# A change to a kernel

A Trainium2 kernel in Tile for eight cores. Each change is traced through the code before it is run; then its result is given, and at the end why.

## The inputs

From the reference program:

~~~python
kernel_name = 'mk_early_fusion_d1_tok_img1024_r4_3e199c'
~~~

The reference program's inputs, by name, type and shape, before any split over the cores:

~~~text
x: bfloat16 [32, 3, 96, 96]
txt: bfloat16 [32, 128, 256]
L0_tok_W_lin: bfloat16 [256, 768]
L0_tok_b_lin: bfloat16 [256]
L0_tok_class_token: bfloat16 [1, 1, 256]
L0_tok_position_embeddings: bfloat16 [1, 37, 256]
L0_attn_Wq: bfloat16 [256, 256]
L0_attn_bq: bfloat16 [256]
L0_attn_Wk: bfloat16 [256, 256]
L0_attn_bk: bfloat16 [256]
L0_attn_Wv: bfloat16 [256, 256]
L0_attn_bv: bfloat16 [256]
L0_attn_Wp: bfloat16 [256, 256]
L0_attn_bp: bfloat16 [256]
L0_ffn_norm_weight: bfloat16 [256]
L0_ffn_router_w: bfloat16 [8, 256]
L0_ffn_router_b: bfloat16 [8]
L0_ffn_fc1_w: bfloat16 [8, 1024, 256]
L0_ffn_fc1_b: bfloat16 [8, 1024]
L0_ffn_fc2_w: bfloat16 [8, 256, 1024]
L0_ffn_fc2_b: bfloat16 [8, 256]
~~~

## The kernel

This version passes the check below. Parts that the changes do not touch are left out, as marked.

~~~python
import ml_dtypes
import numpy as np
from concourse import bass, mybir
from concourse.kernels.custom_comms.mesh import (
    tile_mesh_allgather_device,
    tile_mesh_alltoall_device,
)
DBG = False
dt = mybir.dt
BF, F32, F16 = dt.bfloat16, dt.float32, dt.float16
ACT = mybir.ActivationFunctionType
ALU = mybir.AluOpType
AX = mybir.AxisListType
RG = [list(range(8))]
NEG = -1e30
CAP = 660
SLOT = 64
NI = [128, 128, 101, 128, 128, 101]
STEPS = [8.0, 0.5, 2.0**-5, 2.0**-9, 2.0**-13, 2.0**-17]
def input_shard_spec():
    s = ("core_a", "core_b", "hbm")
    return {
        "x": (s, None, None, None),
        "txt": (s, None, None),
        "L0_ffn_fc1_w": (s, None, None),
        "L0_ffn_fc1_b": (s, None),
        "L0_ffn_fc2_w": (s, None, None),
    }
def _key_pos():
    k = np.arange(126)
    return 4 * (k // 3) + k % 3
class _Pack:
    def __init__(self):
        self.cols, self.parts, self.n = {}, [], 0
    def add(self, name, a):
        full = np.zeros((128, a.shape[1]), np.float32)
        full[: a.shape[0]] = a
        self.cols[name] = (self.n, a.shape[0], a.shape[1])
        self.parts.append(full)
        self.n += a.shape[1]
    def array(self, np_dt):
        return np.concatenate(self.parts, 1).astype(np_dt)
def _constants():
    kp = _key_pos()
    q = np.arange(128)
    cb = _Pack()
    mq = np.where(kp[None, :] <= (37 + q)[:, None], 0.0, NEG)
    mq[:, kp > 164] = NEG
    cb.add("maskq", mq)
    cb.add("maskt", mq.T)
    mqi = np.zeros((128, 28))
    mti = np.full((128, 37), NEG)
    n = np.arange(37)
    blk = np.where(kp[None, :28] <= n[:, None], 0.0, NEG)
    for b2 in range(2):
        mqi[64 * b2 : 64 * b2 + 37] = blk
    for b in range(4):
        mti[32 * b : 32 * b + 28] = blk.T
    cb.add("maskqi", mqi)
    cb.add("maskti", mti)
    cb.add("tri", (q[:, None] <= q[None, :]) * 1.0)
    cb.add("ones", np.ones((128, 128)))
    ca = _Pack()
    ca.add("ident", np.eye(128))
    sel = np.zeros((2, 101))
    sel[0, [0, 64]] = 1
    sel[1, 1:37] = 1
# ... lines 68 to 70 left out
    ch.add("iota", np.tile(np.arange(SLOT) + 1.0, (128, 1)))
    p = np.arange(128)
    ch.add("d16", (p[:, None] % 16 == np.arange(16)[None, :]) * 1.0)
    s_p, r_p = p // 16, p % 16
    s = np.arange(8)
    lt = s_p[:, None] < s[None, :]
    dq = np.where(r_p[:, None] == 0, lt * 1.0, 0.0) + np.where(
        r_p[:, None] == 1, np.where(lt, 0.0, 1.0), 0.0
    )
    ch.add("dq", dq)
    cf = _Pack()
    cf.add("identf", np.eye(128))
    off = (r_p + 1.0)[:, None]
    cf.add("thr0", -128.0 + off * STEPS[0])
# ... lines 85 to 88 left out
    row = (p % 64 < 37) * 1.0
    me = ((p // 16) % 2 == 0) * 1.0
    cf.add("me", np.stack([me, 1 - me], 1))
    j = np.zeros((128, 6))
    j[:, 2::3] = np.where(row > 0, 0.0, NEG)[:, None]
    cf.add("junk", j)
    return ca, cb, ch, cf
def kernel(tc, ins, outs):
    nc = tc.nc
    out = outs[0]
    V, A, G, T, SP = nc.vector, nc.scalar, nc.gpsimd, nc.tensor, nc.sync
    ca, cb, ch, cf = _constants()
    d_ca = nc.inline_tensor(ca.array(ml_dtypes.bfloat16), name="c_a")
    d_cb = nc.inline_tensor(cb.array(ml_dtypes.bfloat16), name="c_bf")
    d_ch = nc.inline_tensor(ch.array(np.float16), name="c_h")
    d_cf = nc.inline_tensor(cf.array(np.float32), name="c_f")
    ctr = [0]
    def ti(b):
        return 3 * (b // 2) + b % 2
    def im(i):
        return 3 * i + 2
    def dbg(name, ap):
        if DBG:
            d = nc.dram_tensor("dbg_" + name, list(ap.shape), ap.dtype)
            SP.dma_start(out=d[:], in_=ap)
    import contextlib
    st = contextlib.ExitStack()
    with st:
        P = st.enter_context(tc.sbuf_pool(name="main", bufs=1))
        W = st.enter_context(tc.sbuf_pool(name="work", bufs=3))
        early = contextlib.ExitStack()
        EP = early.enter_context(tc.sbuf_pool(name="early", bufs=1))
        def tile(shape, d, name):
            return P.tile(shape, d, name=name)
        def etile(shape, d, name):
            return EP.tile(shape, d, name=name)
        def wtile(shape, d, tag, bufs=None):
            ctr[0] += 1
            kw = {} if bufs is None else {"bufs": bufs}
            return W.tile(shape, d, name=f"{tag}_{ctr[0]}", tag=tag, **kw)
        xh = etile([96, 2, 3, 192], BF, "xh")
        def load_x(eng, b):
            src = ins["x"][b].rearrange("c (h two) w -> h c (two w)", two=2)
            eng.dma_start(out=xh[(b % 2) * 48 : (b % 2) * 48 + 48, b // 2], in_=src)
# ... lines 133 to 139 left out
        def load_w(eng, t, n):
            eng.dma_start(out=t[:], in_=ins["L0_attn_" + n][:].rearrange("(k p) d -> p k d", p=128))
        A.dma_start(out=wl[:], in_=ins["L0_tok_W_lin"][:].rearrange("(k p) f -> p k f", p=128))
        load_x(SP, 0)
        load_x(SP, 1)
        A.dma_start(out=cat[:], in_=d_ca[:])
# ... lines 146 to 150 left out
        load_w(SP, wq, "Wq")
        def CB(name):
            p_, t_ = (ca, cat) if name in ca.cols else (cb, cbt)
            o, p, n = p_.cols[name]
            return t_[0:p, o : o + n]
        def CH(name):
            o, p, n = ch.cols[name]
            return cht[0:p, o : o + n]
        def CF(name):
            o, p, n = cf.cols[name]
            return cft[0:p, o : o + n]
        ident = CB("ident")
        ones = CB("ones")
        mnegs = tile([128, 6, 4, 32], BF, "mnegs")
# ... lines 165 to 173 left out
        G.dma_start(out=clsb[0:1, :], in_=ins["L0_tok_class_token"][0])
        G.dma_start(out=clsb[1:2, :], in_=ins["L0_tok_b_lin"][:].unsqueeze(0))
# ... lines 176 to 189 left out
        nwb = etile([128, 256], BF, "nwb")
        SP.dma_start(out=nwb[:], in_=ins["L0_ffn_norm_weight"][:].unsqueeze(0).to_broadcast([128, 256]))
        rb = tile([1, 8], BF, "rb")
        SP.dma_start(out=rb[:], in_=ins["L0_ffn_router_b"][:].unsqueeze(0))
        SP.dma_start(out=cht[:], in_=d_ch[:])
        b2t = tile([8, 256], BF, "b2")
# ... lines 196 to 198 left out
        XT = [etile([96, 8, 128], BF, f"XT{i}") for i in range(2)]
# ... lines 200 to 202 left out
        WT = etile([96, 8, 256], BF, "WT")
# ... lines 204 to 214 left out
        res = tile([128, 6, 256], F32, "res")
        qT = tile([128, 2, 4, 168], BF, "qT")
        kE = tile([128, 2, 4, 126], BF, "kE")
        kO = tile([128, 2, 4, 126], BF, "kO")
# ... lines 219 to 221 left out
        G.memset(vI[:, :, 16:17], 1.0)
        G.memset(mnegs[:], 0.0)
        PTi = tile([128, 4, 4, 37], BF, "PTi")
        yn = tile([128, 6, 256], BF, "yn")
        G.memset(yn[:, 2:6:3, :], 0.0)
# ... lines 227 to 237 left out
        V.memset(mv2[:], 1.0)
        r2 = tile([128, 6], F32, "r2")
        with tc.psum_pool(name="ps", bufs=3) as PS:
            def ps(d=F32, tag=None):
                ctr[0] += 1
                if tag is None:
                    tag = "TMSTMS"[ctr[0] % 6]
                return PS.tile(
                    [128, 512 if d == F32 else 1024], d, name=f"ps{ctr[0]}", tag=tag, bufs={"S": 2, "T": 2, "M": 4}[tag]
                )
            t = ps()
            for i in range(9):
                T.matmul(t[:], wrm[:, 0:128], wrm[:], start=True, stop=True)
            def src_of(i):
                return (txt[:, 2 * (i // 3) + i % 3, :], 128) if i % 3 < 2 else (himg[0:101, i // 3, :], 101)
            def ln_stats(i, src, n, mvt):
                s6 = wtile([128, 6], F32, "s6", bufs=6)
                V.bn_stats(s6[0:n, :], src)
                V.bn_aggr(mvt[0:n, i, :], s6[0:n, :])
            def part(a, sl):
                return a.rearrange("p (h i) -> p h i", i=3)[:, :, sl]
            def ln1(grp, sl):
                for i in grp:
                    s, n = src_of(i)
                    ln_stats(i, s, n, mv)
                V.tensor_scalar(part(rstd[:], sl), part(mv[:, :, 1], sl), 1e-5, None, op0=ALU.add)
                A.activation(part(rstd[:], sl), part(rstd[:], sl), ACT.Ln)
                A.activation(part(rstd[:], sl), part(rstd[:], sl), ACT.Exp, scale=-0.5)
                for i in grp:
                    s, n = src_of(i)
                    V.tensor_scalar(
                        xn[0:n, i, :], s, mv[0:n, i, 0:1], rstd[0:n, i : i + 1], op0=ALU.subtract, op1=ALU.mult
                    )
# ... lines 271 to 282 left out
            for g in range(2):
                t = ps(BF)
                tv = t[0:96, :].rearrange("p (y d) -> p y d", y=4)
                for y in range(4):
                    yy = 4 * g + y
                    for k in range(2):
                        T.transpose(
                            tv[:, y, 128 * k : 128 * k + 128],
                            wlr[:, k, yy].rearrange("p c m -> p (c m)"),
                            ident,
                        )
                if g == 0:
                    V.tensor_copy(WT[:, 0:4, :], tv)
                else:
                    A.copy(WT[:, 4:8, :], tv)
            for i in range(2):
                t = ps(BF)
                tv = t[0:96, 0:576].rearrange("p (w m) -> p w m", w=6)
                for w in range(6):
                    T.transpose(tv[:, w, :], xr[:, i, w].rearrange("p c y m -> p (c y m)"), ident[0:96, 0:96])
                for b2 in range(2):
                    dst = XT[i][:, :, 64 * b2 + 1 : 64 * b2 + 37].rearrange("p y (h w) -> p w h y", w=6)
# ... lines 305 to 323 left out
            def xn_transpose(i):
                t = ps(BF)
                n = NI[i]
                for c in range(2):
                    T.transpose(t[:, c * 128 : c * 128 + n], xn[0:n, i, c * 128 : c * 128 + 128], ident[0:n, 0:n])
                return t[:, 0:256].rearrange("p (c m) -> p c m", c=2)
            def project(lo, hi, klo, khi):
                n, nk = hi - lo, khi - klo
                for cc in range(2):
                    sl = slice(cc * 128, cc * 128 + 128)
                    t = ps()
                    for k in range(2):
                        T.matmul(t[:, 0 : 4 * nk], wk[:, k, sl], xkT[:, k, :, klo:khi], start=(k == 0), stop=(k == 1))
                    tv = t[:, 0 : 4 * nk].rearrange("p (b m) -> p b m", b=4)
                    V.tensor_scalar(
# ... lines 339 to 344 left out
                    for k in range(2):
                        T.matmul(t[:, 0 : 4 * n], wq[:, k, sl], xnT[:, k, :, lo:hi], start=(k == 0), stop=(k == 1))
                    A.activation(
                        qT[:, cc, :, lo:hi],
                        t[:, 0 : 4 * n].rearrange("p (b m) -> p b m", b=4),
                        ACT.Identity,
                        bias=bqs[:, cc : cc + 1],
                        scale=0.25,
                    )
            ln1((0, 1, 3, 4), slice(0, 2))
            for i in (0, 1, 3, 4):
                A.copy(xnT[:, :, 2 * (i // 3) + i % 3, 37:165], xn_transpose(i))
# ... lines 357 to 360 left out
            )
            ln1((2, 5), slice(2, 3))
            for i in (2, 5):
                b0 = 2 * (i // 3)
                dst = xnT[:, :, b0 : b0 + 2, 0:37]
                src = xn_transpose(i).rearrange("p c (b m) -> p c b m", b=2)[:, :, :, 0:37]
                if i == 2:
                    V.tensor_copy(dst, src)
                else:
                    A.copy(dst, src)
            V.tensor_copy(
# ... lines 372 to 377 left out
            def values():
                for b in range(4):
                    t = ps(tag="T")
                    for k in range(2):
                        T.matmul(t[0:126, 0:256], xkT[:, k, b, :], wv[:, k, :], start=(k == 0), stop=(k == 1))
                    A.copy(vA[0:126, b, :, 0:16], t[0:126, 0:256].rearrange("p (h d) -> p h d", h=16))
                t = ps(tag="M")
                for b in range(4):
                    for k in range(2):
                        T.matmul(
                            t[32 * b : 32 * b + 32, 0:256],
                            xkT[:, k, b, 0:32],
                            wv[:, k, :],
                            start=(k == 0),
                            stop=(k == 1),
                        )
                V.tensor_copy(vI[:, :, 0:16], t[:, 0:256].rearrange("p (h d) -> p h d", h=16))
            def folded_bias():
                t = ps(tag="M")
                T.matmul(t[:, 0:256], ones[0:1, :], bp[:], start=True, stop=False)
                for k in range(2):
                    T.matmul(
                        t[:, 0:256], bvT[:, k : k + 1].to_broadcast([128, 128]), wp[:, k, :], start=False, stop=(k == 1)
                    )
                V.tensor_copy(bpr[:], t[:, 0:256])
                for i in range(6):
                    s, n = src_of(i)
                    G.tensor_tensor(res[0:n, i, :], s, bpr[0:n, :], op=ALU.add)
            def scale_weights():
                for g in range(2):
                    k = slice(4 * g, 4 * g + 4)
                    G.tensor_tensor(w1f[:], w1n[:, k], nwb[:].unsqueeze(1).to_broadcast([128, 4, 256]), op=ALU.mult)
                    G.tensor_tensor(w1n[:, k], w1f[:], w1f[:, :, 255:256].to_broadcast([128, 4, 256]), op=ALU.subtract)
            w1f = etile([128, 4, 256], F32, "w1f")
            def prepare_w1(c):
                t = ps(BF, tag="M")
                for f in range(8):
                    T.transpose(t[:, 128 * f : 128 * f + 128], w1n[:, f, c * 128 : c * 128 + 128], ident)
                A.copy(w1o[:, c, :], t[:])
                if c == 1:
                    SP.dma_start(out=w1o[127:128, 1, :], in_=ins["L0_ffn_fc1_b"][:])
                    tile_mesh_allgather_device(
                        tc, W1[:], w1o[:].rearrange("p a b -> p (a b)"), "R p f -> S p R f", replica_groups=RG
                    )
            def prepare_w2():
                t = ps(BF, tag="M")
                for k in range(2):
                    T.transpose(t[:, 8 * k : 8 * k + 8], rw[:, 128 * k : 128 * k + 128], ident[0:8, 0:8])
                for k in range(2):
                    V.tensor_scalar(wrT[:, k, :], t[:, 8 * k : 8 * k + 8], nw[:, k : k + 1], None, op0=ALU.mult)
                for g in range(2):
                    t = ps(BF, tag="M")
                    for f in range(4):
                        for c in range(2):
                            T.transpose(
                                t[:, (2 * f + c) * 128 : (2 * f + c) * 128 + 128],
                                w2n[:, c, (4 * g + f) * 128 : (4 * g + f) * 128 + 128],
                                ident,
                            )
                    if g == 0:
                        A.copy(w2o[:, 0:4, :], t[:].rearrange("p (f h) -> p f h", f=4))
                    else:
                        V.tensor_copy(w2o[:, 4:8, :], t[:].rearrange("p (f h) -> p f h", f=4))
            def khalf(par):
                return kE if par == 0 else kO
            IMG = 4
            mTs = {}
            tiles_of = {0: [0], 1: [1], 2: [3], 3: [4], IMG: [2, 5]}
            def s_group(u, S, grp):
                for j in grp:
                    S[j] = ps(tag="S")
                    if u != IMG:
                        T.matmul(
                            S[j][:, 0:504].rearrange("p (s k) -> p s k", s=4)[:, :, 28:126],
                            ident,
                            CB("maskq")[:, 28:126].unsqueeze(1).to_broadcast([128, 4, 98]),
                            start=True,
                            stop=False,
                            skip_group_check=True,
                        )
                    else:
                        T.matmul(
                            S[j][0:101, 0:224].rearrange("p (s k) -> p s k", s=8),
                            ident[:, 0:101],
                            CB("maskqi").unsqueeze(1).to_broadcast([128, 8, 28]),
                            start=True,
                            stop=False,
                        )
                if u != IMG:
                    for s in range(4):
                        for j in grp:
                            r = slice(32 * j, 32 * j + 32)
                            T.matmul(
                                S[j][:, 126 * s : 126 * s + 126],
                                qT[r, s // 2, u, 37:165],
                                khalf(s % 2)[r, s // 2, u, :],
                                start=False,
                                stop=(s == 3),
                                skip_group_check=True,
                            )
                else:
                    for b in range(4):
                        i, b2 = b // 2, b % 2
                        for s in range(4):
                            for j in grp:
                                r = slice(32 * j, 32 * j + 32)
                                T.matmul(
                                    S[j][64 * b2 : 64 * b2 + 37, 112 * i + 28 * s : 112 * i + 28 * s + 28],
                                    qT[r, s // 2, b, 0:37],
                                    khalf(s % 2)[r, s // 2, b, 0:28],
                                    start=False,
                                    stop=(b >= 2 and s == 3),
                                )
                for j in grp:
                    if u != IMG:
                        V.tensor_reduce(
                            mneg[u][:, j, 0:4],
                            S[j][:, 0:504].rearrange("p (s k) -> p s k", s=4),
                            axis=AX.X,
                            op=ALU.max,
                            negate=True,
                        )
                    else:
                        V.tensor_reduce(
                            mnegs[0:101, 4:6, j, 0:4],
                            S[j][0:101, 0:224].rearrange("p (i s k) -> p i s k", i=2, s=4),
                            axis=AX.X,
                            op=ALU.max,
                            negate=True,
                        )
            Ss, PTs = {}, {}
            def scores(u, grp):
                s_group(u, Ss.setdefault(u, [None] * 4), grp)
            def max_rows(u):
                jobs = [(u, 128)] if u != IMG else [(4, 101), (5, 101)]
                out_ = []
                t = ps(BF, tag="M")
                for x_, (m, n) in enumerate(jobs):
                    T.transpose(
                        t[:, 128 * x_ : 128 * x_ + n], mneg[m][0:n].rearrange("p j s -> p (j s)"), ident[0:n, 0:n]
                    )
                for x_, (m, n) in enumerate(jobs):
                    mT = wtile([128, 128], BF, "mT", bufs=4)
                    A.copy(mT[:, 0:n], t[:, 128 * x_ : 128 * x_ + n])
                    out_.append(mT)
                mTs[u] = out_
            def normalise(y, o, dst, n):
                yv = y[o, 0:272].rearrange("p (h d) -> p h d", h=16)
                rc = wtile([128, 16], F32, "rc")
                V.reciprocal(rc[o, :], yv[:, :, 16])
                V.tensor_tensor(
                    dst.rearrange("p (h d) -> p h d", h=16),
                    yv[:, :, 0:16],
                    rc[o, :].unsqueeze(2).to_broadcast([n, 16, 16]),
                    op=ALU.mult,
                )
            def st_group(u, PT, grp):
                ST = {}
                mT = mTs[u]
                for j in grp:
                    ST[j] = ps(tag="T")
                    if u != IMG:
                        T.matmul(
                            ST[j][0:126, :].rearrange("p (s q) -> p s q", s=4),
                            ident[0:126, 0:126],
                            CB("maskt").unsqueeze(1).to_broadcast([126, 4, 128]),
                            start=True,
                            stop=False,
                        )
                    else:
                        T.matmul(
                            ST[j][:, 0:148].rearrange("p (s q) -> p s q", s=4),
                            ident,
                            CB("maskti").unsqueeze(1).to_broadcast([128, 4, 37]),
                            start=True,
                            stop=False,
                        )
                if u != IMG:
                    blocks = [(u, slice(0, 126), slice(0, 126), slice(37, 165), 128, mT[0], 0)]
                else:
                    blocks = [
                        (b, slice(0, 32), slice(32 * b, 32 * b + 32), slice(0, 37), 37, mT[b // 2], 64 * (b % 2))
                        for b in range(4)
                    ]
                for b, ks, os, qs, nq, mt, mo in blocks:
                    nk = ks.stop - ks.start
                    for s in range(4):
                        for m in range(2):
                            for j in grp:
                                r = slice(32 * j, 32 * j + 32)
                                r4 = slice(32 * j, 32 * j + 4)
                                o = ST[j][os, nq * s : nq * s + nq]
                                if m == 0:
                                    T.matmul(
                                        o, khalf(s % 2)[r, s // 2, b, ks], qT[r, s // 2, b, qs], start=False, stop=False
                                    )
                                else:
                                    T.matmul(
                                        o,
                                        ident[r4, 32 * j + s : 32 * j + s + 1].to_broadcast([4, nk]),
                                        mt[r4, mo : mo + nq],
                                        start=False,
                                        stop=(s == 3),
                                    )
                for j in grp:
                    if u != IMG:
                        A.activation(PT[0:126, j], ST[j][0:126, :].rearrange("p (s q) -> p s q", s=4), ACT.Exp)
                    else:
                        A.activation(PT[:, j], ST[j][:, 0:148].rearrange("p (s q) -> p s q", s=4), ACT.Exp)
            def weights_of(u, grp):
                if u not in PTs:
                    PTs[u] = PTi if u == IMG else wtile([128, 4, 4, 128], BF, "PT", bufs=2)
                st_group(u, PTs[u], grp)
            def mix(u):
                PT = PTs[u]
                if u != IMG:
                    y = ps(tag="M")
                    yv = y[:, 0:272].rearrange("p (h d) -> p h d", h=16)
                    for j in range(4):
                        for s in range(4):
                            hd = (s // 2) * 8 + 2 * j + s % 2
                            T.matmul(yv[:, hd, :], PT[0:126, j, s, :], vA[0:126, u, hd, :], start=True, stop=True)
                    normalise(y, slice(0, 128), yn[:, ti(u), :], 128)
                    return
                for i in range(2):
                    y = ps(tag="M")
                    for b in (2 * i, 2 * i + 1):
                        o = slice(64 * (b % 2), 64 * (b % 2) + 37)
                        yv = y[o, 0:272].rearrange("p (h d) -> p h d", h=16)
                        for j in range(4):
                            for s in range(4):
                                hd = (s // 2) * 8 + 2 * j + s % 2
                                T.matmul(
                                    yv[:, hd, :],
                                    PT[32 * b : 32 * b + 32, j, s, :],
                                    vI[32 * b : 32 * b + 32, hd, :],
                                    start=True,
                                    stop=True,
                                )
                        normalise(y, o, yn[o, im(i), :], 37)
            def rows_T(u):
                tl = tiles_of[u]
                t = ps(BF, tag="M")
                for x_, i in enumerate(tl):
                    n = NI[i]
                    for c in range(2):
                        o = 256 * x_ + 128 * c
                        T.transpose(t[:, o : o + n], yn[0:n, i, c * 128 : c * 128 + 128], ident[0:n, 0:n])
                for x_, i in enumerate(tl):
                    n = NI[i]
                    A.copy(
                        yT[:, :, i, 0:n],
                        t[:, 256 * x_ : 256 * x_ + 256].rearrange("p (c m) -> p c m", c=2)[:, :, 0:n],
                    )
            def rstd_of(u):
                tl = tiles_of[u]
                if u == IMG:
                    return r2[0:101, 2:6:3], mv2[0:101, 2:6:3, 1]
                return r2[:, tl[0] : tl[0] + 1], mv2[:, tl[0], 1:2]
            def project_rows(u):
                tl = tiles_of[u]
                t = ps(tag="M")
                for x_, i in enumerate(tl):
                    n = NI[i]
                    for c in range(2):
                        T.matmul(
                            t[0:n, 256 * x_ : 256 * x_ + 256], yT[:, c, i, 0:n], wp[:, c, :], start=(c == 0), stop=(c == 1)
                        )
                for x_, i in enumerate(tl):
                    n = NI[i]
                    V.tensor_tensor(h2[0:n, i, :], t[0:n, 256 * x_ : 256 * x_ + 256], res[0:n, i, :], op=ALU.add)
                for i in tl:
                    n = NI[i]
                    ln_stats(i, h2[0:n, i, :], n, mv2)
                rv, vv = rstd_of(u)
                V.tensor_scalar(rv, vv, 1.0 + 1e-5, 1e-10, op0=ALU.mult, op1=ALU.add)
                A.activation(rv, rv, ACT.Ln)
                A.activation(rv, rv, ACT.Exp, scale=-0.5)
            def normalise_rows(u):
                tl = tiles_of[u]
                t = ps(BF, tag="M")
                for x_, i in enumerate(tl):
                    n = NI[i]
                    V.tensor_scalar(
                        xn2[0:n, i, :], h2[0:n, i, :], mv2[0:n, i, 0:1], r2[0:n, i : i + 1], op0=ALU.subtract, op1=ALU.mult
                    )
                    for c in range(2):
                        o = 256 * x_ + 128 * c
                        T.transpose(t[:, o : o + n], xn2[0:n, i, c * 128 : c * 128 + 128], ident[0:n, 0:n])
                for x_, i in enumerate(tl):
                    n = NI[i]
                    A.copy(
                        xn2T[:, :, i, 0:n],
                        t[:, 256 * x_ : 256 * x_ + 256].rearrange("p (c m) -> p c m", c=2)[:, :, 0:n],
                    )
            order = [0, 1, IMG, 2, 3]
            no = len(order)
            values()
            folded_bias()
            prepare_w2()
            scale_weights()
            tile_mesh_allgather_device(
                tc, W2[:], w2o[:].rearrange("p a b -> p (a b)"), "R p f -> S p R f", replica_groups=RG
            )
            E_ = mybir.EngineType
            SG, TG = ((0, 1), (2, 3)), ((0, 1), (2, 3))
            for g in SG:
                scores(order[0], g)
            max_rows(order[0])
            for g in SG:
                scores(order[1], g)
            for x_, u in enumerate(order):
                nxt = order[x_ + 1] if x_ + 1 < no else None
                prv = order[x_ - 1] if x_ else None
                for g in TG:
                    weights_of(u, g)
                if nxt is not None:
                    max_rows(nxt)
                mix(u)
                if x_ + 2 < no:
                    for g in SG:
                        scores(order[x_ + 2], g)
                if prv is not None:
                    rows_T(prv)
                    project_rows(prv)
                    normalise_rows(prv)
                if x_ in (1, 2):
                    prepare_w1(x_ - 1)
            rows_T(order[-1])
            project_rows(order[-1])
            normalise_rows(order[-1])
            early.close()
            late = st.enter_context(tc.sbuf_pool(name="late", bufs=1, reuse_waits="tile"))
            L = ps()
            Lv = L[:, 0:48].rearrange("p (i e) -> p i e", i=6)
            for i in range(6):
                n = NI[i]
                T.matmul(Lv[:, i, :], ones[0:1, :], rb[:], start=True, stop=False)
                for c in range(2):
                    T.matmul(Lv[:, i, :], xn2T[:, c, i, :], wrT[:, c, :], start=False, stop=(c == 1))
            mx = tile([128, 6], F32, "mx")
            V.tensor_reduce(mx[:], Lv, axis=AX.X, op=ALU.max)
            sh = tile([128, 6, 8], F32, "sh")
            V.tensor_tensor(sh[:], Lv, mx[:].unsqueeze(2).to_broadcast([128, 6, 8]), op=ALU.subtract)
            ex = tile([128, 6, 8], F32, "ex")
            A.activation(ex[:], sh[:], ACT.Exp)
            sm = tile([128, 6], F32, "sm")
            V.tensor_reduce(sm[:], ex[:], axis=AX.X, op=ALU.add)
            ls = tile([128, 6], F32, "ls")
            A.activation(ls[:], sm[:], ACT.Ln)
            lp0 = tile([128, 6, 8], F32, "lp0")
            V.tensor_tensor(lp0[:], sh[:], ls[:].unsqueeze(2).to_broadcast([128, 6, 8]), op=ALU.subtract)
            lp = tile([128, 6, 8], F32, "lp")
            V.scalar_tensor_tensor(
                lp[:], lp0[:], -104.0, CF("junk").unsqueeze(2).to_broadcast([128, 6, 8]), op0=ALU.max, op1=ALU.add
            )
            lpr = tile([128, 6, 8, 16], F32, "lpr")
            V.tensor_copy(
                lpr[:].rearrange("p i e r -> p (i e) r"),
                lp[:].rearrange("p i e -> p (i e)").unsqueeze(2).to_broadcast([128, 48, 16]),
            )
            snd = tile([128, CAP], F32, "snd")
            t1, t2 = ps(), ps()
            for i in range(6):
                b = 2 * (i // 3) + i % 3
                dst = t1[:, 128 * b : 128 * b + 128] if i % 3 < 2 else t2[:, 128 * (i // 3) : 128 * (i // 3) + 128]
                T.transpose(dst, lpr[:, i].rearrange("p e r -> p (e r)"), CF("identf"))
            V.tensor_copy(snd[:, 0:512], t1[:])
# ... lines 746 to 755 left out
            pr = tile([128, 6, 8], F32, "pr")
            A.activation(pr[:], lp[:], ACT.Exp)
            tc.keep_in_program_order(A.preload_act_table_set("gelu_and_others"))
            thr = CF("thr0")
            scr = tile([128, CAP], BF, "scr")
            d16, dq = CH("d16"), CH("dq")
            def count(thr, sel, ncol):
                cnt = wtile([128, 1], F16, "cnt")
                with nc.allow_low_precision(reason="counts up to 660 are exact in fp16"):
                    V.tensor_scalar(scr[:], rcv[:], thr, 0.0, op0=ALU.is_ge, op1=ALU.add, accum_out=cnt[:])
                t = ps()
                T.matmul(t[:, 0:ncol], cnt[:].to_broadcast([128, 128]), sel, start=True, stop=True)
                return t
            for it in range(6):
# ... lines 770 to 787 left out
            X = count(thr, dq, 8)
# ... lines 789 to 794 left out
            def bc(ap):
                return ap.unsqueeze(1).to_broadcast([128, 6, 8])
# ... lines 797 to 872 left out
        every = [late.tile([128, 8, 768], BF, name=f"every{h}") for h in range(2)]
        for h in range(2):
            G.memset(ot[h][96:128, 2, :], 0.0)
        with tc.psum_pool(name="pa", bufs=1) as PA, tc.psum_pool(name="pb", bufs=1) as PB:
            def accs(h, tag):
                a2 = PA.tile([128, 2, 256], F32, name=f"acc{tag}{h}", tag="acct")
                a1 = PA.tile([128, 256], F32, name=f"aci{tag}{h}", tag="acci")
                return [a2[:, 0, :], a2[:, 1, :], a1[:]]
            def onehot(zs):
                Gt = wtile([128, 3, 2, SLOT], BF, "G", bufs=3)
                V.tensor_tensor(
                    Gt[:],
                    CH("iota").unsqueeze(1).unsqueeze(1).to_broadcast([128, 3, 2, SLOT]),
                    zs.unsqueeze(3).to_broadcast([128, 3, 2, SLOT]),
                    op=ALU.is_equal,
                )
                return Gt
            class Job:
                pass
            def gather(tag, h, zs, gp):
                q = Job()
                Gt = onehot(zs)
                def G2(i):
                    return Gt[:, i].rearrange("p e s -> p (e s)")
                xp = PB.tile([128, 258], F32, name=f"xp{tag}", tag="xp", bufs=2)
# ... lines 898 to 914 left out
                cp = PB.tile([128, 3, 128], BF, name=f"cp{tag}", tag="cp", bufs=1)
# ... lines 916 to 922 left out
            def fc1(q, m, w1):
                hp = PB.tile([128, 8, SLOT], F32, name=f"hp{q.tag}_{m}", tag="hp", bufs=2)
# ... lines 925 to 935 left out
            def fc2(q, w2):
                yp = PB.tile([128, 256], F32, name=f"yp{q.tag}", tag="yp")
# ... lines 938 to 948 left out
            def combine(q, acc, first, last):
                for i in range(3):
                    T.matmul(
                        acc[i], q.C[:, i, :], q.ye[:], start=(first and i != 1), stop=last, skip_group_check=True
                    )
# ... lines 954 to 983 left out
            def start_gather(x_):
                h, p = x_ // 4, x_ % 4
                return gather(
                    f"{x_}",
                    h,
                    z[:, 3 * h : 3 * h + 3, 2 * p : 2 * p + 2],
                    lambda i: gn[:, 3 * h + i, 2 * p : 2 * p + 2],
                )
            def w1_of(x_):
                return lambda m, o, n: W1[:, 2 * (x_ % 4) + m, o : o + n]
            def w2_of(x_):
                return lambda m, o, n: W2[:, 2 * (x_ % 4) + m, o : o + n]
            def half_acc(h):
                acc = accs(h, "")
                for i in range(3):
                    c0 = 128 * (3 * h + i)
                    T.matmul(
                        acc[i], gnT[:, c0 : c0 + 128], b2t[:], start=(i != 1), stop=False, skip_group_check=True
                    )
                return acc
            def emit(h, acc):
                for i in range(3):
                    n = NI[i]
                    V.tensor_tensor(ot[h][0:n, i, :], acc[i][0:n], h2[0:n, 3 * h + i, :], op=ALU.add)
            def send(h):
                tile_mesh_allgather_device(
                    tc, every[h][:], ot[h][:].rearrange("p i d -> p (i d)"), "R p f -> S p R f", replica_groups=RG
                )
                ev = every[h][:].rearrange("p r (i d) -> p r i d", i=3)
                ov = out.rearrange("(r b) t d -> b t r d", b=4)
                for b in range(2):
                    eng = SP
                    eng.dma_start(out=ov[2 * h + b, 37:165], in_=ev[:, :, b, :])
                    eng.dma_start(out=ov[2 * h + b, 0:37], in_=ev[64 * b : 64 * b + 37, :, 2, :])
# ... lines 1018 to 1039 left out
~~~

## The check

Each version is built for the chip and then run in the instruction-level simulator with its race detector on. The run must end, and the outputs must be finite and agree with the reference within bounds. A version can fail by a data race, a semaphore race, a deadlock, NaN or inf, wrong values, a read of memory that it has not written, or a refusal by the build. The simulator fills memory that was never written with NaN and refuses most reads of bytes that still belong to an earlier tile. Tile gives a tile its slot at its first write; tiles of one tag take their slots in the order in which the code first writes them, while other ready work may be reordered; a deadlock over slots is found when the kernel is built.

## Change 1, to the kernel above

~~~diff
--- before.py
+++ after.py
@@ -47,7 +47,23 @@
     mq = np.where(kp[None, :] <= (37 + q)[:, None], 0.0, NEG)
     mq[:, kp > 164] = NEG
     cb.add("maskq", mq)
-    cb.add("maskt", mq.T)
+    blk_k = np.clip((np.arange(126) - 28) // 24, -1, 4)
+    blk_q = q // 32
+    cb.add("diagt", np.where(blk_k[None, :] == blk_q[:, None], mq, 0.0))
+    stair = np.where(blk_q[:, None] < np.arange(1, 5)[None, :], NEG, 0.0)
+    cb.add("stair", stair)
+    sl = np.zeros((128, 128))
+    ind = np.zeros((128, 126))
+    sel4 = np.zeros((128, 4, 126))
+    for j in range(4):
+        for r in range(4):
+            sl[32 * j + r] = stair[:, r]
+            ind[32 * j + r] = blk_k == r + 1
+            sel4[32 * j + 4 + r] = (blk_k == r + 1)[None, :]
+            sel4[32 * j + r, r] = 1.0
+    cb.add("stairl", sl)
+    cb.add("ind", ind)
+    cb.add("sel4", sel4.reshape(128, 504))
     mqi = np.zeros((128, 28))
     mti = np.full((128, 37), NEG)
     n = np.arange(37)
@@ -241,9 +257,9 @@
             def ps(d=F32, tag=None):
                 ctr[0] += 1
                 if tag is None:
-                    tag = "TMSTMS"[ctr[0] % 6]
+                    tag = "ST"[ctr[0] % 2]
                 return PS.tile(
-                    [128, 512 if d == F32 else 1024], d, name=f"ps{ctr[0]}", tag=tag, bufs={"S": 2, "T": 2, "M": 4}[tag]
+                    [128, 512 if d == F32 else 1024], d, name=f"ps{ctr[0]}", tag=tag, bufs=4
                 )
             t = ps()
             for i in range(9):
@@ -381,7 +397,7 @@
                     for k in range(2):
                         T.matmul(t[0:126, 0:256], xkT[:, k, b, :], wv[:, k, :], start=(k == 0), stop=(k == 1))
                     A.copy(vA[0:126, b, :, 0:16], t[0:126, 0:256].rearrange("p (h d) -> p h d", h=16))
-                t = ps(tag="M")
+                t = ps(tag="T")
                 for b in range(4):
                     for k in range(2):
                         T.matmul(
@@ -393,7 +409,7 @@
                         )
                 V.tensor_copy(vI[:, :, 0:16], t[:, 0:256].rearrange("p (h d) -> p h d", h=16))
             def folded_bias():
-                t = ps(tag="M")
+                t = ps(tag="T")
                 T.matmul(t[:, 0:256], ones[0:1, :], bp[:], start=True, stop=False)
                 for k in range(2):
                     T.matmul(
@@ -410,7 +426,7 @@
                     G.tensor_tensor(w1n[:, k], w1f[:], w1f[:, :, 255:256].to_broadcast([128, 4, 256]), op=ALU.subtract)
             w1f = etile([128, 4, 256], F32, "w1f")
             def prepare_w1(c):
-                t = ps(BF, tag="M")
+                t = ps(BF, tag="S")
                 for f in range(8):
                     T.transpose(t[:, 128 * f : 128 * f + 128], w1n[:, f, c * 128 : c * 128 + 128], ident)
                 A.copy(w1o[:, c, :], t[:])
@@ -420,13 +436,13 @@
                         tc, W1[:], w1o[:].rearrange("p a b -> p (a b)"), "R p f -> S p R f", replica_groups=RG
                     )
             def prepare_w2():
-                t = ps(BF, tag="M")
+                t = ps(BF, tag="S")
                 for k in range(2):
                     T.transpose(t[:, 8 * k : 8 * k + 8], rw[:, 128 * k : 128 * k + 128], ident[0:8, 0:8])
                 for k in range(2):
                     V.tensor_scalar(wrT[:, k, :], t[:, 8 * k : 8 * k + 8], nw[:, k : k + 1], None, op0=ALU.mult)
                 for g in range(2):
-                    t = ps(BF, tag="M")
+                    t = ps(BF, tag="S")
                     for f in range(4):
                         for c in range(2):
                             T.transpose(
@@ -446,16 +462,7 @@
             def s_group(u, S, grp):
                 for j in grp:
                     S[j] = ps(tag="S")
-                    if u != IMG:
-                        T.matmul(
-                            S[j][:, 0:504].rearrange("p (s k) -> p s k", s=4)[:, :, 28:126],
-                            ident,
-                            CB("maskq")[:, 28:126].unsqueeze(1).to_broadcast([128, 4, 98]),
-                            start=True,
-                            stop=False,
-                            skip_group_check=True,
-                        )
-                    else:
+                    if u == IMG:
                         T.matmul(
                             S[j][0:101, 0:224].rearrange("p (s k) -> p s k", s=8),
                             ident[:, 0:101],
@@ -471,8 +478,31 @@
                                 S[j][:, 126 * s : 126 * s + 126],
                                 qT[r, s // 2, u, 37:165],
                                 khalf(s % 2)[r, s // 2, u, :],
+                                start=(s == 0),
+                                stop=False,
+                                skip_group_check=True,
+                            )
+                    for j in grp:
+                        r4 = slice(32 * j, 32 * j + 4)
+                        T.matmul(
+                            S[j][:, 0:504].rearrange("p (s k) -> p s k", s=4)[:, :, 52:126],
+                            CB("stairl")[r4, :],
+                            CB("ind")[r4, 52:126].unsqueeze(1).to_broadcast([4, 4, 74]),
+                            start=False,
+                            stop=False,
+                            skip_group_check=True,
+                        )
+                    for t_ in range(4):
+                        for j in grp:
+                            a_ = (j + t_) % 4
+                            r = slice(32 * a_, 32 * a_ + 32)
+                            k0 = 28 + 24 * a_
+                            T.matmul(
+                                S[j][:, 0:504].rearrange("p (s k) -> p s k", s=4)[:, :, k0 : k0 + 24],
+                                ident[r, :],
+                                CB("maskq")[r, k0 : k0 + 24].unsqueeze(1).to_broadcast([32, 4, 24]),
                                 start=False,
-                                stop=(s == 3),
+                                stop=(t_ == 3),
                                 skip_group_check=True,
                             )
                 else:
@@ -511,7 +541,7 @@
             def max_rows(u):
                 jobs = [(u, 128)] if u != IMG else [(4, 101), (5, 101)]
                 out_ = []
-                t = ps(BF, tag="M")
+                t = ps(BF, tag="S")
                 for x_, (m, n) in enumerate(jobs):
                     T.transpose(
                         t[:, 128 * x_ : 128 * x_ + n], mneg[m][0:n].rearrange("p j s -> p (j s)"), ident[0:n, 0:n]
@@ -536,15 +566,7 @@
                 mT = mTs[u]
                 for j in grp:
                     ST[j] = ps(tag="T")
-                    if u != IMG:
-                        T.matmul(
-                            ST[j][0:126, :].rearrange("p (s q) -> p s q", s=4),
-                            ident[0:126, 0:126],
-                            CB("maskt").unsqueeze(1).to_broadcast([126, 4, 128]),
-                            start=True,
-                            stop=False,
-                        )
-                    else:
+                    if u == IMG:
                         T.matmul(
                             ST[j][:, 0:148].rearrange("p (s q) -> p s q", s=4),
                             ident,
@@ -553,12 +575,47 @@
                             stop=False,
                         )
                 if u != IMG:
-                    blocks = [(u, slice(0, 126), slice(0, 126), slice(37, 165), 128, mT[0], 0)]
-                else:
-                    blocks = [
-                        (b, slice(0, 32), slice(32 * b, 32 * b + 32), slice(0, 37), 37, mT[b // 2], 64 * (b % 2))
-                        for b in range(4)
-                    ]
+                    for s in range(4):
+                        for j in grp:
+                            r = slice(32 * j, 32 * j + 32)
+                            T.matmul(
+                                ST[j][0:126, 128 * s : 128 * s + 128],
+                                khalf(s % 2)[r, s // 2, u, :],
+                                qT[r, s // 2, u, 37:165],
+                                start=(s == 0),
+                                stop=False,
+                                skip_group_check=True,
+                            )
+                    for t_ in range(4):
+                        for j in grp:
+                            a_ = (j + t_) % 4
+                            r = slice(32 * a_, 32 * a_ + 32)
+                            T.matmul(
+                                ST[j][0:126, :].rearrange("p (s q) -> p s q", s=4)[:, :, 32 * a_ : 32 * a_ + 32],
+                                CB("diagt")[r, :],
+                                ident[r, r].unsqueeze(1).to_broadcast([32, 4, 32]),
+                                start=False,
+                                stop=False,
+                                skip_group_check=True,
+                            )
+                    for s in range(4):
+                        for j in grp:
+                            r8 = slice(32 * j, 32 * j + 8)
+                            T.matmul(
+                                ST[j][0:126, 128 * s : 128 * s + 128],
+                                CB("sel4")[r8, 126 * s : 126 * s + 126],
+                                mT[0][r8, :],
+                                start=False,
+                                stop=(s == 3),
+                                skip_group_check=True,
+                            )
+                    for j in grp:
+                        A.activation(PT[0:126, j], ST[j][0:126, :].rearrange("p (s q) -> p s q", s=4), ACT.Exp)
+                    return
+                blocks = [
+                    (b, slice(0, 32), slice(32 * b, 32 * b + 32), slice(0, 37), 37, mT[b // 2], 64 * (b % 2))
+                    for b in range(4)
+                ]
                 for b, ks, os, qs, nq, mt, mo in blocks:
                     nk = ks.stop - ks.start
                     for s in range(4):
@@ -580,18 +637,15 @@
                                         stop=(s == 3),
                                     )
                 for j in grp:
-                    if u != IMG:
-                        A.activation(PT[0:126, j], ST[j][0:126, :].rearrange("p (s q) -> p s q", s=4), ACT.Exp)
-                    else:
-                        A.activation(PT[:, j], ST[j][:, 0:148].rearrange("p (s q) -> p s q", s=4), ACT.Exp)
+                    A.activation(PT[:, j], ST[j][:, 0:148].rearrange("p (s q) -> p s q", s=4), ACT.Exp)
             def weights_of(u, grp):
                 if u not in PTs:
-                    PTs[u] = PTi if u == IMG else wtile([128, 4, 4, 128], BF, "PT", bufs=2)
+                    PTs[u] = PTi if u == IMG else wtile([128, 4, 4, 128], BF, "PT", bufs=3)
                 st_group(u, PTs[u], grp)
             def mix(u):
                 PT = PTs[u]
                 if u != IMG:
-                    y = ps(tag="M")
+                    y = ps(tag="T")
                     yv = y[:, 0:272].rearrange("p (h d) -> p h d", h=16)
                     for j in range(4):
                         for s in range(4):
@@ -600,7 +654,7 @@
                     normalise(y, slice(0, 128), yn[:, ti(u), :], 128)
                     return
                 for i in range(2):
-                    y = ps(tag="M")
+                    y = ps(tag="T")
                     for b in (2 * i, 2 * i + 1):
                         o = slice(64 * (b % 2), 64 * (b % 2) + 37)
                         yv = y[o, 0:272].rearrange("p (h d) -> p h d", h=16)
@@ -617,7 +671,7 @@
                         normalise(y, o, yn[o, im(i), :], 37)
             def rows_T(u):
                 tl = tiles_of[u]
-                t = ps(BF, tag="M")
+                t = ps(BF, tag="S")
                 for x_, i in enumerate(tl):
                     n = NI[i]
                     for c in range(2):
@@ -636,7 +690,7 @@
                 return r2[:, tl[0] : tl[0] + 1], mv2[:, tl[0], 1:2]
             def project_rows(u):
                 tl = tiles_of[u]
-                t = ps(tag="M")
+                t = ps(tag="T")
                 for x_, i in enumerate(tl):
                     n = NI[i]
                     for c in range(2):
@@ -655,7 +709,7 @@
                 A.activation(rv, rv, ACT.Exp, scale=-0.5)
             def normalise_rows(u):
                 tl = tiles_of[u]
-                t = ps(BF, tag="M")
+                t = ps(BF, tag="S")
                 for x_, i in enumerate(tl):
                     n = NI[i]
                     V.tensor_scalar(
@@ -679,33 +733,26 @@
             tile_mesh_allgather_device(
                 tc, W2[:], w2o[:].rearrange("p a b -> p (a b)"), "R p f -> S p R f", replica_groups=RG
             )
-            E_ = mybir.EngineType
-            SG, TG = ((0, 1), (2, 3)), ((0, 1), (2, 3))
-            for g in SG:
-                scores(order[0], g)
+            G.tensor_copy(
+                mnegs[:, 0:4, :, 4:8], CB("stair").unsqueeze(1).unsqueeze(1).to_broadcast([128, 4, 4, 4])
+            )
+            ALL = (0, 1, 2, 3)
+            scores(order[0], ALL)
             max_rows(order[0])
-            for g in SG:
-                scores(order[1], g)
+            scores(order[1], ALL)
             for x_, u in enumerate(order):
-                nxt = order[x_ + 1] if x_ + 1 < no else None
-                prv = order[x_ - 1] if x_ else None
-                for g in TG:
-                    weights_of(u, g)
-                if nxt is not None:
-                    max_rows(nxt)
+                weights_of(u, ALL)
+                if x_ + 1 < no:
+                    max_rows(order[x_ + 1])
                 mix(u)
                 if x_ + 2 < no:
-                    for g in SG:
-                        scores(order[x_ + 2], g)
-                if prv is not None:
-                    rows_T(prv)
-                    project_rows(prv)
-                    normalise_rows(prv)
+                    scores(order[x_ + 2], ALL)
                 if x_ in (1, 2):
                     prepare_w1(x_ - 1)
-            rows_T(order[-1])
-            project_rows(order[-1])
-            normalise_rows(order[-1])
+            for u in order:
+                rows_T(u)
+                project_rows(u)
+                normalise_rows(u)
             early.close()
             late = st.enter_context(tc.sbuf_pool(name="late", bufs=1, reuse_waits="tile"))
             L = ps()
~~~

### Trace

1. Hunks in order.
 - `_constants`: `maskt` goes. `diagt` (126 columns), `stair` (4), `stairl` (128), `ind` (126) and `sel4` (504) join `cb`.
 - `ps`: tags S and T only, `bufs=4` each. Former M users are spread over S and T.
 - `s_group`: for text tiles the leading mask matmul goes. Now `start=(s == 0)`, then a 4-row stair matmul, then four 32-row diagonal matmuls.
 - `st_group`: for text tiles the order is keys×queries, diagonal (`diagt`), then an 8-row `sel4` matmul against `mT[0]`. The image path keeps its own blocks.
 - `PT` gets 3 buffers.
 - Driver: a Pool copy into `mnegs[:, 0:4, :, 4:8]`, groups of four, and the row tails moved after the loop.

2. Does the mask still come out the same? Keys: `blk_k` is -1 for k 0..27, 0 for 28..51, 1 for 52..75, 2 for 76..99, 3 for 100..123, 4 for 124 and 125. Positions are `4*(k//3)+k%3`: k=27 gives 36, k=28 gives 37, k=51 gives 68, k=52 gives 69, k=123 gives 164, k=124 gives 165.
 The old rule is allowed if kp <= 37+q, and NEG above 164. Query block a spans 37+32a to 68+32a, exactly the positions of key block a. A lower key block is therefore fully allowed, a higher one fully masked, and an equal one partial. Block 4 is always masked, and `stair[:, 3]` is NEG for every q since q//32 < 4. The decomposition is exact.

3. Does `s_group` compute it? `stairl[32j+r]` holds `stair[:, r]`, and `ind[32j+r]` marks key block r+1. The product over four rows gives NEG where q//32 < blk_k, on keys 52..125 (74 columns, matching `[4, 4, 74]`). Keys below 52 need none.
 For the diagonal, a=0 writes columns 28..51 and a=3 writes 100..123. `ident[r, :]` puts mask rows 32a..32a+31 on those partitions and adds zero elsewhere. Finite NEG times zero is zero. No cell receives two NEGs. The values match.

4. Does `st_group` match? `diagt[r, :]` is 32 by 126, and `ident[r, r]` selects queries 32a..32a+31, so output [k, q] is `diagt[q, k]`. `sel4[32j+r, r]` is all ones: at slice s, row 32j+s adds the negated maximum. Rows 32j+4+r add `stair[q, r]` for key block r+1 at each s, because the assignment `sel4[32j+4+r] = ...` broadcasts over all four s.
 `mT` partition 32j+s is column s of `mnegs[:, m, j]`, as `max_rows` flattens j and s with 32 per j. The definition of `mneg` is left out. The printed image reduction writes `mnegs[0:101, 4:6]`, consistent with text in 0..3, which is where the stair copy lands.

5. Who writes columns 4..7 before the first transpose? `G.memset(mnegs[:], 0.0)`, then the new `G.tensor_copy` from `stair`, both before `max_rows(order[0])` in code. The reductions write columns 0:4 only, so nothing overwrites the stair. Tile orders the Pool write before the TensorE read. Both operands are SBUF bf16, so Pool is legal. Image tiles 4 and 5 keep zeros, and their path reads only `r4`.

6. Are the has_written bits right without a covering first matmul? The s=0 matmul has M=128 (126 in ST), touching all four quadrants. The Trainium skill's PSUM page says such a first matmul clears the whole 2 KiB bank over the quadrants written. Slices s=1..3 then find clear bits and overwrite; the later mask matmuls find set bits and add. All 504 (512 in ST) columns are written before the reduce or Exp.
 This needs s=0 to precede s=1 although their columns are disjoint. `half_acc` already relies on that: acc[0] starts, and acc[1] in the same `a2` bank does not. Same-bank TensorE pairs keep queue order, so the flags hold.

7. Do different row tiles meet in one bank? The old text code had row tile j alone in bank j after a full-height mask. Now t_=1 sends row tile j+1 into bank j. In the Trainium skill's PSUM page, two TensorE writes from different row tiles into one bank × quadrant at the same time raise a collision, and queue order alone does not exclude it.
 Trace with all four tiles live. t_=0 issues (row 0, bank 0), (1,1), (2,2), (3,3). t_=1 issues (1,0), (2,1), (3,2), (0,3). The (1,0) matmul must follow (1,1) on row tile 1, which starts and ends after (0,0). The (0,3) matmul starts after (3,2), which waits for row tile 3 to finish (3,3). Later turns repeat the pattern. `sel4` s=0 on (0,0) follows (0,1) of t_=3, issued after (3,0). All widths in a turn are equal: 96 columns in S, 128 in ST.
 In code order, the rotation keeps same-bank writes from overlapping, since matmuls start and end in program order.

8. Can the schedule break that rotation? If S[0] receives its slot while S[1] still waits for a reduction, the ready work for j=0 could be placed consecutively: (0,0), (1,0), (2,0), all into bank 0. Nothing but queue order would separate them. Whether the scheduler does this cannot be read from the printed lines, nor can whether the detector counts row-tile overlap. This remains open and is the main risk.

9. Banks and slots: 4 + 4 tiles of 2 KiB (512 fp32 or 1024 bf16) fill the eight banks, as 2+2+4 did. A leftover `tag="M"` in an omitted line would overflow, but none is printed. Can slots lock? `scores` holds four S tiles, each freed by its own reduction, which needs no further S tile. `max_rows` takes one S tile and frees it by copies to SBUF. `weights_of` holds four T tiles, freed by Exp once `mT` exists; `mT` comes from earlier S tiles. `mix` takes T tiles freed by `normalise`. `project_rows` takes T and needs `yT`, produced through S by the preceding `rows_T`. `t1, t2` hold two at most. No cycle appears.

10. Moved tails: `rows_T`, `project_rows` and `normalise_rows` read `yn`, `res`, `h2` and `mv2` at per-tile indices, so postponing them overwrites nothing. They still precede `early.close()`. `prepare_w1` keeps its two calls after `scale_weights`. `E_`, `SG`, `TG` and `maskt` have no remaining printed use.

11. Space: constants grow by 888-128 = 760 bf16 columns, 1520 bytes, and the extra PT buffer adds 4096 bytes. The declaration of `cbt` is left out and the total cannot be formed. The growth is about 5.5 KiB out of roughly 208 KiB.

12. Weighing: mask algebra, bits, first writers and slots all close. The riskiest new access is `ident[r, :]` with r on row tile `(j + t_) % 4` writing bank j. The line `a_ = (j + t_) % 4` under `for t_ ... for j in grp` closes it in code order, with a residue if slot waits regroup the matmuls. A pass is expected, with a bank conflict as the likeliest failure.

Verdict before the run: it passes the check (chance of passing: 66 in 100).

### Result

The version failed with a data race.

~~~text
concourse.bass_interp.WorkerRaceCondition: Worker process crashed during simulation: 1 (exit code 1), 2 (exit code 1), 3 (exit code 1), 4 (exit code 1), 5 (exit code 1), 6 (exit code 1), 7 (exit code 1), 8 (exit code 1)
Worker 1 raised bass_rust.PsumBankConflict: PSUM bank conflict (core 0): PE WRITE(ps38_460) and the earlier PE WRITE(ps38_460) both use PSUM bank 5, partitions 0-31, and nothing orders them: the earlier instruction is PE instruction #284 and engine PE is only synchronized with PE instructions through #220. PSUM collision: two Tensor Engine matmuls from different row tiles (stationary operands at SBUF partitions 0 and 32, tiling mode 32x128) write the same PSUM bank quadrant (partitions 0-127 and 0-127) without ordering. The PE array runs different row tiles of one tiling mode concurrently; on  [cut]
Prior Instruction I-484 :  PE Matmult out=[dt.float32@ps38_460_set+28:[[512, 128], [126, 4], [1, 24]]] in=[dt.bfloat16@cbt_106_set+28:[[1335, 32], [0, 4], [1, 24]], dt.bfloat16@cat_105_set:[[229, 32], [1, 128]]] start_tensor_calc=False stop_tensor_calc=False tile_size=(32, 128) tile_position=(0, 0) ldweights=False  layer=timed_kernel
Current Instruction I-488 :  PE Matmult out=[dt.float32@ps38_460_set+52:[[512, 128], [126, 4], [1, 24]]] in=[dt.bfloat16@cbt_106_set+42772:[[1335, 32], [0, 4], [1, 24]], dt.bfloat16@cat_105_set+7328:[[229, 32], [1, 128]]] start_tensor_calc=False stop_tensor_calc=False tile_size=(32, 128) tile_position=(32, 0) ldweights=False  layer=timed_kernel
Prior Instruction Traceback:
File "kernel.py", line 740, in kernel
scores(order[0], ALL)
File "kernel.py", line 540, in scores
s_group(u, Ss.setdefault(u, [None] * 4), grp)
File "kernel.py", line 500, in s_group
T.matmul(
Current Instru
~~~

## Why change 1 failed

Another version passed the same check. Against the failing version:

~~~diff
--- before.py
+++ after.py
@@ -46,10 +46,13 @@
     cb = _Pack()
     mq = np.where(kp[None, :] <= (37 + q)[:, None], 0.0, NEG)
     mq[:, kp > 164] = NEG
-    cb.add("maskq", mq)
     blk_k = np.clip((np.arange(126) - 28) // 24, -1, 4)
     blk_q = q // 32
-    cb.add("diagt", np.where(blk_k[None, :] == blk_q[:, None], mq, 0.0))
+    dblk = mq[0:32, 28:52]
+    mb = np.zeros((128, 198))
+    mb[:, 100:124] = np.tile(dblk, (4, 1))
+    cb.add("mband", mb)
+    cb.add("band", (np.arange(224)[None, :] == 96 + (q % 32)[:, None]) * 1.0)
     stair = np.where(blk_q[:, None] < np.arange(1, 5)[None, :], NEG, 0.0)
     cb.add("stair", stair)
     sl = np.zeros((128, 128))
@@ -494,13 +497,12 @@
                         )
                     for t_ in range(4):
                         for j in grp:
-                            a_ = (j + t_) % 4
-                            r = slice(32 * a_, 32 * a_ + 32)
-                            k0 = 28 + 24 * a_
+                            r = slice(32 * j, 32 * j + 32)
+                            k0 = 28 + 24 * t_
                             T.matmul(
                                 S[j][:, 0:504].rearrange("p (s k) -> p s k", s=4)[:, :, k0 : k0 + 24],
-                                ident[r, :],
-                                CB("maskq")[r, k0 : k0 + 24].unsqueeze(1).to_broadcast([32, 4, 24]),
+                                CB("band")[r, 96 - 32 * t_ : 224 - 32 * t_],
+                                CB("mband")[r, 100:124].unsqueeze(1).to_broadcast([32, 4, 24]),
                                 start=False,
                                 stop=(t_ == 3),
                                 skip_group_check=True,
@@ -588,11 +590,10 @@
                             )
                     for t_ in range(4):
                         for j in grp:
-                            a_ = (j + t_) % 4
-                            r = slice(32 * a_, 32 * a_ + 32)
+                            r = slice(32 * j, 32 * j + 32)
                             T.matmul(
-                                ST[j][0:126, :].rearrange("p (s q) -> p s q", s=4)[:, :, 32 * a_ : 32 * a_ + 32],
-                                CB("diagt")[r, :],
+                                ST[j][0:126, :].rearrange("p (s q) -> p s q", s=4)[:, :, 32 * t_ : 32 * t_ + 32],
+                                CB("mband")[r, 72 - 24 * t_ : 198 - 24 * t_],
                                 ident[r, r].unsqueeze(1).to_broadcast([32, 4, 32]),
                                 start=False,
                                 stop=False,
~~~

The diagonal loop in `s_group` rotates row tiles over one bank: `a_ = (j + t_) % 4`, `r = slice(32 * a_, 32 * a_ + 32)`, output `S[j]`. For j=0, t_=0 contracts partitions 0-31 (row tile 0) into columns from 28. At t_=1, partitions 32-63 (row tile 1) write the same tile from column 52. Those are I-484 and I-488, in `ps38_460`, bank 5, tile positions (0, 0) and (32, 0). They are four matmuls apart, in the code order. Both are PE instructions, so only queue order stands between them, and the message says PE is synchronized only through #220 while the earlier one is #284.

The deciding rule, in the message and on the Trainium skill's PSUM page: different row tiles of one tiling mode may not write one bank × quadrant at the same time, and software must synchronize them. `st_group` has the same rotation.

The repair sets `r = slice(32 * j, 32 * j + 32)` in both loops and shifts the mask through `band` and `mband`, so bank j sees row tile j alone: a cure. The PSUM page measures such overlap on the chip as error 1004 or wrong sums. The turns here keep the two writes four matmuls apart, so whether they overlap on silicon is not run and not settled.

The trace in hindsight. Step 7 asked the right question and closed it wrongly: "In code order, the rotation keeps same-bank writes from overlapping, since matmuls start and end in program order." Ordered starts and ends do not show that one ends before the next begins; the chain treats waiting for a row tile as an order that synchronizes two different row tiles. Step 7 itself had noted that queue order is not enough. The printed loop shows j=0 going to row tiles 0, 1, 2, 3 with no wait between.

Step 8 made the fault depend on regrouping by the scheduler; the reported pair stands in code order. Step 12 named the riskiest access correctly but let `a_ = (j + t_) % 4` close it.

Step 7 also says the old text bank held row tile j alone "after a full-height mask", which is right: that mask contracted 128 rows of `ident` in `s_group` and 126 in `st_group`, hence not a row tile of the 32-row mode.

To carry over. When a change contracts over partition slices that differ between matmuls into one PSUM tile, list the row tile of every write to that bank. Two different row tiles of one tiling mode that write one bank × quadrant need a real ordering, and issue order with other matmuls between is not one.
